# A change to a kernel

A Trainium2 kernel in raw Bass. Each change is traced through the code before it is run; then its result is given, and at the end why.

## The inputs

From the reference program:

~~~python
kernel_name = 'mk_hybrid_d1_jaxref_r8_65fd55'
~~~

The reference program's inputs, by name, type and shape:

~~~text
L0_attn_a_x: float32 [4, 1024, 128]
L0_attn_a_conv_w: float32 [128, 1, 4]
L0_attn_a_conv_b: float32 [128]
L0_attn_a_qk_w: float32 [256, 128]
L0_attn_a_v_w: float32 [256, 128]
L0_attn_a_g_w: float32 [256, 128]
L0_attn_a_g_b: float32 [256]
L0_attn_a_o_w: float32 [128, 256]
L0_attn_a_ln_g: float32 [128]
L0_attn_a_ln_b: float32 [128]
L0_attn_a_freqs: float32 [16, 16]
L0_attn_a_gamma: float32 [16, 1, 1]
L0_attn_b_Wq: float32 [128, 128]
L0_attn_b_Wk: float32 [128, 128]
L0_attn_b_Wv: float32 [128, 128]
L0_attn_b_Wo: float32 [128, 128]
L0_ffn_wqkv: float32 [2, 128, 1536]
L0_ffn_q_scale: float32 [2, 64]
L0_ffn_k_scale: float32 [2, 64]
L0_ffn_wo: float32 [2, 512, 128]
L0_ffn_ln_g: float32 [2, 128]
L0_ffn_ln_b: float32 [2, 128]
L0_ffn_w1: float32 [2, 128, 682]
L0_ffn_b1: float32 [2, 682]
L0_ffn_w2: float32 [2, 341, 128]
L0_ffn_b2: float32 [2, 128]
~~~

## The kernel

This version passes the check below. Parts that the changes do not touch are left out, as marked.

~~~python
import math
from contextlib import ExitStack
import concourse.bass as bass
from concourse import mybir
P = 128
NB, T = 4, 1024
NT = T // P
PAD = 4
EPS = 1e-5
F32 = mybir.dt.float32
BF16 = mybir.dt.bfloat16
ALU = mybir.AluOpType
ACT = mybir.ActivationFunctionType
AX_X = mybir.AxisListType.X
DEPTH = 2
NH, DH = 8, 64
INNER = NH * DH
NPAIR = NH // 2
WIN = 64
WK = P + WIN
HID_DIM = P * 4 * 2 // 3
NHC = 3
HC = -(-HID_DIM // NHC)
QUAD = 4
NQ = NH // QUAD
NSTEP = NB * NQ
LAG = 3
PR = 4
CT = 2
TABLES = CT + 1 + 10 * CT + 2
BH, BD = 16, 8
BG = 4
NG = NB * BH // BG
PARTS = 3
KS9 = PARTS * PARTS * BD
class Count:
    def __init__(self, sem, per, credit=0):
        self.sem, self.per, self.credit = sem, per, credit
    def at(self, g, k):
        return g * self.per + (self.credit + k)
def allocators(nc, ctx, prefix):
    def sb(name, shape, dt=F32):
        return ctx.enter_context(nc.sbuf_tensor(prefix + name, shape, dt))
    def ps(name, shape, dt=F32):
        return ctx.enter_context(nc.psum_tensor(prefix + name, shape, dt))
    def sem(name):
        return nc.alloc_semaphore(prefix + name)
    return sb, ps, sem
class Norm:
    def __init__(self, sem, keep, chunks, banks, dst, rs, sq):
        self.keep, self.chunks, self.banks = keep, chunks, banks
        self.dst, self.rs, self.sq = dst, rs, sq
        self.s_centred = sem("n_centred")
        self.s_squared = sem("n_squared")
        self.s_copied = sem("n_copied")
        self.s_var = sem("n_var")
        self.s_ln = sem("n_ln")
        self.s_rstd = sem("n_rstd")
        self.s_out = sem("n_out")
# ... lines 60 to 90 left out
    def vector(self, dve):
        for c in range(self.chunks):
            dve.wait_ge(self.s_centred, c + 1)
            dve.tensor_copy(self.dst(c), self.banks[c % 2][:, :]).then_inc(self.s_copied, 1)
        for c in range(self.chunks):
            dve.wait_ge(self.s_squared, self.chunks)
            dve.wait_ge(self.s_rstd, c + 1)
            dve.tensor_tensor(self.dst(c), self.dst(c), self.rs(c), ALU.mult).then_inc(self.s_out, 1)
def half_columns(buffer, pad=0):
    return lambda c: buffer[:, c // 2, pad + c % 2 * 512:pad + (c % 2 + 1) * 512]
def ffn_stage(nc, d, keep, stage):
    X, ident = keep["X"], keep["ident"]
    with nc.cleanup_on_exit(), ExitStack() as ctx:
        sb, ps, sem = allocators(nc, ctx, f"ffn{stage}_")
        Y = sb("Y", [P, 2, NB, PAD + T])
        U = sb("U", [P, NB, PAD + T])
# ... lines 107 to 111 left out
        COLS = sb("COLS", [P, 3])
        QS = sb("QS", [P, 2, DH])
# ... lines 114 to 116 left out
        RAW = sb("RAW", [P, 2, 2, NH, DH])
        SQ = sb("SQ", [P, 2, NH, DH])
        SS = sb("SS", [P, 2 * NH])
        SC = sb("SC", [P, 2, 2 * NH])
        RN = sb("RN", [P, 2, 2 * NH])
# ... lines 122 to 124 left out
        QK = sb("QK", [P, 2, NPAIR, P])
        QT = sb("QT", [P, 2, NPAIR, 2, P])
        KT = sb("KT", [P, NB, NPAIR, WK])
        Vcur = sb("Vcur", [P, NB, INNER])
        Voff = sb("Voff", [P, NB, INNER])
        NM = sb("NM", [P, PR, QUAD])
        DEN = sb("DEN", [P, PR, QUAD])
        RDEN = sb("RDEN", [P, PR, QUAD])
        PB = sb("PB", [P, PR, QUAD, P])
        PT = sb("PT", [P, 2, QUAD, P])
        OT = sb("OT", [P, NPAIR, NB, P])
        H2 = sb("H2", [P, NB, P])
        HC2, SQ2, RS, HN = (sb(name, [P, NB * P]) for name in ("HC2", "SQ2", "RS", "HN"))
        AG = sb("AG", [HC, 2, NHC, NB * P])
# ... lines 139 to 152 left out
        sumsq, clamped, rnorm = count("sumsq", NB, 1), count("clamped", NB, 1), count("rnorm", NB, 2)
# ... lines 154 to 162 left out
        MLP_MM = 3 + 2 * NHC + 1
# ... lines 164 to 169 left out
        PROJ_USE = [("q", 2), ("k", 2), ("v", 2), ("qt", 1), ("kt", 1)]
        def proj_use(kind, b):
            place = next(i for i, use in enumerate(PROJ_USE) if use[0] == kind)
            return len(PROJ_USE) * (b - PROJ_USE[place][1]) + place
        def proj_bank(kind, b):
            return proj_ps[proj_use(kind, b) % 2]
        def wait_proj_bank(pe, kind, b, g):
            step, place = divmod(proj_use(kind, b) - 2, len(PROJ_USE))
            was, ahead = PROJ_USE[place]
            c = step + ahead
            if was in "qk":
                pe.wait_ge(raw.sem, raw.at(g, 2 * c + 1 + "qk".index(was)))
            elif was == "v":
                pe.wait_ge(v_read.sem, v_read.at(g, c + 1))
            elif was == "qt":
                pe.wait_ge(qt.sem, qt.at(g, c + 1))
            else:
                pe.wait_ge(kt.sem, kt.at(g, c + 1))
        N_ATTN_LOADS, N_MLP_LOADS = 3, 5
        MLP_AT = {(1, 0): 0, (1, 1): 1, (2, 0): 2, (3, 0): 3, (3, 1): 4}
        MLP_LAST = 5
# ... lines 191 to 236 left out
        def cols(t, late=0):
            return bass.ds(t * P + (PAD - late), P)
        block = ctx.enter_context(nc.Block())
        @block.sync
        def _(sp):
            sp.dma_start(masks[:, :, :], d["band"]).then_inc(s_const, 16)
            with sp.Fori(0, DEPTH) as l:
                layer = bass.ds(l, 1)
                sp.wait_ge(v_proj.sem, v_proj.at(l * NT, 0))
                sp.wait_ge(rope_sum.sem, rope_sum.at(l * NT, 0))
                sp.dma_start(Wqkv[:, :, :], d["wqkv"][layer].rearrange("a k (c n) -> k (a c) n", c=3))\
                  .then_inc(s_attn_w, 16)
                sp.dma_start(QS[:, :, :], d["scales"][layer].broadcast_to([P, 2, DH])).then_inc(s_attn_w, 16)
                sp.dma_start(rope[:, :, :, :, :], d["rope"].rearrange("k p t c e -> p k t c e")).then_inc(s_attn_w, 16)
                sp.wait_ge(ynext.sem, ynext.at(l * NT - 1, 1))
                sp.dma_start(Wo[:, :, :], d["wo"][layer].rearrange("a (q k) n -> k (a q) n", k=P)).then_inc(s_mlp_w, 16)
                sp.dma_start(W1[:, :, :, :], d["w1"][layer].rearrange("a k h j n -> k (a h) j n")).then_inc(s_mlp_w, 16)
                sp.dma_start(B1[:, :, :], d["b1"][layer].rearrange("a n h j -> n (a h) j")).then_inc(s_mlp_w, 16)
                sp.dma_start(W2[:, :, :], d["w2"][layer].rearrange("a k j n -> k (a j) n")).then_inc(s_mlp_w, 16)
                sp.dma_start(COLS[:, :], d["columns"][layer].rearrange("a p n -> p (a n)")).then_inc(s_mlp_w, 16)
# ... lines 257 to 266 left out
            def enter(l):
                pe.wait_ge(s_attn_w, (l + 1) * (16 * N_ATTN_LOADS))
# ... lines 269 to 465 left out
        def _(dve):
            dve.memset(Y[:, :, :, 0:PAD], 0.0).then_inc(s_pads, 1)
            dve.memset(U[:, :, 0:PAD], 0.0).then_inc(s_pads, 1)
            norm.vector(dve)
            dve.wait_ge(s_zero, 4)
            dve.wait_ge(s_pads, 2)
            dve.wait_ge(norm.s_out, norm.chunks)
            for c in (sumsq, clamped, roped, qk, kt, gate, ynext):
                dve.sem_inc(c.sem, c.credit)
            def enter(l):
                dve.wait_ge(s_attn_w, (l + 1) * (16 * N_ATTN_LOADS))
                spread = lambda a: a.unsqueeze(1).broadcast_to([P, NT] + list(a.shape[1:]))
                dve.tensor_tensor(rope[:, 0, :, :, :], rope[:, 0, :, :, :], spread(QS[:, :, :]), ALU.mult)\
                   .then_inc(s_scaled, 1)
                for h in range(2):
                    a, b = slice(32 * h, 32 * h + 32), slice(32 - 32 * h, 64 - 32 * h)
                    dve.tensor_tensor(rope[:, 1, :, :, a], rope[:, 1, :, :, a], spread(QS[:, :, b]), ALU.mult)\
                       .then_inc(s_scaled, 1)
                dve.wait_ge(s_scaled, 3 * l + 3)
            def attention(name, n, g, t, l):
# ... lines 486 to 498 left out
                if name == "norms":
                    b = n
                    dve.wait_ge(raw.sem, raw.at(g, 2 * b + 2))
                    dve.wait_ge(clamped.sem, clamped.at(g, b))
                    dve.reduce_sum(SS[:, :], SQ[:, :, :, :].rearrange("p c h e -> p (c h) e"), AX_X)\
                       .then_inc(sumsq.sem, 1)
# ... lines 505 to 509 left out
                    dve.wait_ge(rnorm.sem, rnorm.at(g, b - 1))
                    dve.tensor_scalar(SC[:, b % 2, :], SS[:, :], 1e-24, None, ALU.max).then_inc(clamped.sem, 1)
                    for h in range(2):
                        a, c = slice(32 * h, 32 * h + 32), slice(32 - 32 * h, 64 - 32 * h)
# ... lines 514 to 546 left out
            def mlp(n, g, t, l):
                if n == 0:
                    dve.wait_ge(mlp_mm.sem, mlp_mm.at(g, 1))
                    dve.tensor_tensor(U[:, :, cols(t)], mlp_ps[0][:, :].rearrange("p (b c) -> p b c", b=NB),
                                      Y[:, bass.ds(l, 1), :, cols(t)].rearrange("p a b c -> p (a b) c"), ALU.add)\
                       .then_inc(u.sem, 1)
                if n == 1:
                    dve.wait_ge(mlp_mm.sem, mlp_mm.at(g, 2))
                    dve.tensor_copy(HC2[:, :], mlp_ps[1][:, :]).then_inc(centred.sem, 1)
                if n == 2:
# ... lines 557 to 560 left out
                    dve.wait_ge(hn.sem, hn.at(g, 1))
                    dve.tensor_scalar(HN[:, :], HN[:, :], COLS[:, 0:1], COLS[:, 1:2], ALU.mult, ALU.add)\
                       .then_inc(hn.sem, 1)
                if n in (3, 4):
                    for j in range(0, 1) if n == 3 else range(1, NHC):
                        dve.wait_ge(mlp_mm.sem, mlp_mm.at(g, 5 + 2 * j))
                        dve.tensor_scalar(AG[:, 1, j, :], mlp_ps[0][0:HC, :], B1[:, 1, j:j + 1], None, ALU.add)\
                           .then_inc(gate.sem, 1)
                if n == 4:
# ... lines 570 to 574 left out
                if n == 5:
                    other = l * -1 + 1
                    dve.wait_ge(mlp_mm.sem, mlp_mm.at(g, MLP_MM))
                    dve.scalar_tensor_tensor(
                        out=Y[:, bass.ds(other, 1), :, cols(t)].rearrange("p a b c -> p (a b) c"),
                        in0=mlp_ps[1][:, :].rearrange("p (b c) -> p b c", b=NB), scalar=COLS[:, 2:3],
                        in1=U[:, :, cols(t)], op0=ALU.add, op1=ALU.add).then_inc(ynext.sem, 1)
            later = {(2, 1) if part == 2 else at: part for at, part in MLP_AT.items()}
            groups(dve, enter, attention, quad, mlp, later)
            dve.wait_ge(ynext.sem, ynext.at(DEPTH * NT - 1, 1))
            for b in range(NB):
                dve.tensor_tensor(X[:, b * T:(b + 1) * T], X[:, b * T:(b + 1) * T], Y[:, 0, b, PAD:PAD + T], ALU.add)\
                   .then_inc(s_added, 1)
            dve.wait_ge(s_added, NB)
        @block.gpsimd
        def _(pool):
            pool.memset(QT[:, :, :, :, :], 0.0).then_inc(s_zero, 1)
            pool.memset(KT[:, :, :, :], 0.0).then_inc(s_zero, 1)
            pool.memset(Vcur[:, :, :], 0.0).then_inc(s_zero, 1)
            pool.memset(Voff[:, :, :], 0.0).then_inc(s_zero, 1)
            pool.memset(mhalf[:, :], -0.5).then_inc(s_half, 1)
            pool.wait_ge(s_half, 1)
            pool.sem_inc(rnorm.sem, rnorm.credit)
            pool.sem_inc(rope_sum.sem, rope_sum.credit)
            def attention(name, n, g, t, l):
                if name == "norms":
                    b = n
                    pool.wait_ge(clamped.sem, clamped.at(g, b + 1))
                    pool.tensor_tensor(RN[:, b % 2, :], SC[:, b % 2, :], mhalf[:, :], ALU.pow).then_inc(rnorm.sem, 1)
                if name == "sum":
                    b = n
                    pool.wait_ge(roped.sem, roped.at(g, b + 1))
                    pool.tensor_tensor(T1[:, b % 2, :, :, :], T1[:, b % 2, :, :, :], T2[:, b % 2, :, :, :], ALU.add)\
                        .then_inc(rope_sum.sem, 1)
            def quad(n, g, t, now, before):
                s = n - 1
                if now if s >= 0 else before:
                    pool.wait_ge(rden.sem, rden.at(g, s + 1))
                    pool.tensor_tensor(PB[:, s % PR, :, :], PB[:, s % PR, :, :],
                                       RDEN[:, s % PR, :].unsqueeze(2).broadcast_to([P, QUAD, P]), ALU.mult)\
                        .then_inc(normed.sem, 1)
            groups(pool, lambda l: None, attention, quad, None)
def attn_a_stage(nc, d, keep):
    X, ident = keep["X"], keep["ident"]
    with nc.cleanup_on_exit(), ExitStack() as ctx:
        sb, ps, sem = allocators(nc, ctx, "attn_a_")
        XIN = sb("XIN", [P, NB * NT, P])
        XN = sb("XN", [P, NB, PAD + T])
        Wq, Wv, Wg = sb("Wq", [P, CT, P]), sb("Wv", [P, CT, P]), sb("Wg", [P, CT, P])
        Wo = sb("Wo", [P, CT, P])
        heads16 = sb("heads16", [P, P])
# ... lines 626 to 630 left out
        ang = sb("ang", [P, T])
        cos = sb("cos", [P, CT, T])
        decay = sb("decay", [P, CT, T])
        rdecay = sb("rdecay", [P, CT, T])
# ... lines 635 to 637 left out
        XC = sb("XC", [P, T])
        SQ = sb("SQ", [P, T])
        RAW = sb("RAW", [P, T])
        RN = sb("RN", [P, T])
        Q = sb("Q", [P, PAD + T])
        A = sb("A", [P, T])
        G = sb("G", [P, T])
        M = sb("M", [P, T])
        OUT = sb("OUT", [P, CT, T])
        RS = sb("RS", [P, NB, T])
        bank = [ps(f"bank{i}", [P, 512]) for i in range(8)]
        norm = Norm(sem, keep, NB * T // 512, bank[0:4], dst=half_columns(XN, PAD),
                    rs=lambda c: XIN[:, 4 * c:4 * c + 4, :].rearrange("p t c -> p (t c)"),
                    sq=SQ[:, :].rearrange("p (a t) -> p a t", a=2))
        O = XIN
        end = Norm(lambda name: sem("end_" + name), keep, NB * T // 512, bank[0:4], dst=half_columns(XN, PAD),
                   rs=half_columns(RS), sq=SQ[:, :].rearrange("p (a t) -> p a t", a=2))
        qk_ps, ss_ps, v_ps, g_ps = (bank[2 * i:2 * i + 2] for i in range(4))
        s_x, s_w, s_xt, s_xe, s_zero, s_tab, s_gp, s_trig, s_sin = (
            sem(n) for n in ("x", "w", "xt", "xe", "zero", "tab", "gp", "trig", "sin"))
        count = lambda name, per, credit=0: Count(sem(name), per, credit)
        qk_mm, ss_mm, v_mm, g_mm = (count(n, 1, 1) for n in ("qk_mm", "ss_mm", "v_mm", "g_mm"))
        squared, copied, clamped, lnq, rnorm, gated = (
            count(n, 1, 1) for n in ("squared", "copied", "clamped", "lnq", "rnorm", "gated"))
        q_ready, kcos, decayed, av, avg, summed, scaled, out_ready = (
            count(n, 1, 1) for n in ("q_ready", "kcos", "decayed", "av", "avg", "summed", "scaled", "out_ready"))
        conv = count("conv", 4)
        o_mm, o_read = count("o_mm", 1, 1), count("o_read", 1, 1)
        s_gained, s_added = sem("gained"), sem("added")
        NWA = 14
        block = ctx.enter_context(nc.Block())
        @block.sync
        def _(sp):
            for b in range(NB):
                sp.dma_start(XIN[:, b * NT:(b + 1) * NT, :], d["x"][b].rearrange("(t p) c -> p t c", p=P)).then_inc(s_x, 16)
            for n in ("ident", "centre", "mean", "eps", "identb"):
                sp.dma_start(keep[n][:, :], d[n]).then_inc(s_x, 16)
        @block.gpsimd
        def _(pool):
            for dst, src in ((pos[:, :], d["pos"].broadcast_to([P, T])), (freqs[:, :], d["freqs"]),
                             (gamma[:, :], d["gamma"]), (cw[:, :], d["conv_w"]), (cb[:, :], d["conv_b"]),
                             (Wq[:, :, :], d["qk_wT"].rearrange("k (c n) -> k c n", c=CT)),
                             (heads16[:, :], d["heads16"]),
                             (Wv[:, :, :], d["v_wT"].rearrange("k (c n) -> k c n", c=CT)),
                             (Wg[:, :, :], d["g_wT"].rearrange("k (c n) -> k c n", c=CT)),
                             (Wo[:, :, :], d["o_wT"].rearrange("(c k) n -> k c n", c=CT)),
                             (gb[:, :], d["g_b"]), (lg[:, :], d["ln_g"]), (lb[:, :], d["ln_b"]),
                             (shift[:, :], d["shift"])):
                pool.dma_start(dst, src).then_inc(s_w, 16)
            pool.wait_ge(s_w, 16 * NWA)
            for c in (kcos, decayed):
                pool.sem_inc(c.sem, c.credit)
            pool.wait_ge(s_tab, TABLES)
            pool.wait_ge(s_sin, CT)
            with pool.Fori(0, NB) as b:
                for c in range(CT):
                    n = b * CT + c
                    pool.wait_ge(gated.sem, gated.at(n, 1))
                    pool.tensor_tensor(G[:, :], G[:, :], decay[:, c, :], ALU.mult).then_inc(decayed.sem, 1)
                    pool.wait_ge(q_ready.sem, q_ready.at(n, 1))
                    pool.wait_ge(summed.sem, summed.at(n, 0))
                    pool.tensor_tensor(A[:, :], cos[:, c, :], Q[:, PAD - 1:PAD - 1 + T], ALU.add)\
                        .then_inc(kcos.sem, 1)
        @block.tensor
        def _(pe):
            pe.wait_ge(s_x, 16 * 9)
            for c in range(NB * T // 512):
                if c >= 2:
                    pe.wait_ge(s_xe, c - 1)
                for i in range(4):
                    last = pe.transpose(bank[4 + c % 2][:, i * P:(i + 1) * P], XIN[:, 4 * c + i, :], ident[:, :])
                last.then_inc(s_xt, 1)
            norm.tensor(pe, lambda c: X[:, c * 512:(c + 1) * 512], lambda pe, c: pe.wait_ge(s_xe, c + 1))
            for c in (qk_mm, ss_mm, v_mm, g_mm, o_mm):
                pe.sem_inc(c.sem, c.credit)
            pe.wait_ge(s_w, 16 * NWA)
            pe.wait_ge(norm.s_out, norm.chunks)
            def product(banks, weights, source):
                for h in range(2):
                    last = pe.matmul(banks[h][:, :], weights, source[:, h * 512:(h + 1) * 512], start=True, stop=True)
                return last
            with pe.Fori(0, NB) as b:
                pe.wait_ge(conv.sem, conv.at(b, 4))
                for c in range(CT):
                    n = b * CT + c
                    if c == 0:
                        pe.wait_ge(o_read.sem, o_read.at(b, 0))
                    pe.wait_ge(copied.sem, copied.at(n, 0))
                    product(qk_ps, Wq[:, c, :], XC).then_inc(qk_mm.sem, 1)
                    pe.wait_ge(gated.sem, gated.at(n, 0))
                    product(g_ps, Wg[:, c, :], XC).then_inc(g_mm.sem, 1)
                    pe.wait_ge(av.sem, av.at(n, 0))
                    product(v_ps, Wv[:, c, :], XC).then_inc(v_mm.sem, 1)
                    pe.wait_ge(squared.sem, squared.at(n, 1))
                    pe.wait_ge(clamped.sem, clamped.at(n, 0))
                    product(ss_ps, heads16[:, :], SQ).then_inc(ss_mm.sem, 1)
                pe.wait_ge(out_ready.sem, out_ready.at(b * CT, CT))
                pe.wait_ge(copied.sem, copied.at(b * CT, CT))
                for h in range(2):
                    for c in range(CT):
                        last = pe.matmul(qk_ps[h][:, :], Wo[:, c, :], OUT[:, c, h * 512:(h + 1) * 512],
                                         start=(c == 0), stop=(c == CT - 1))
                last.then_inc(o_mm.sem, 1)
            pe.wait_ge(o_read.sem, o_read.at(NB - 1, 1))
            pe.wait_ge(clamped.sem, clamped.at(NB * CT, 0))
            end.tensor(pe, lambda c: O[:, 4 * c:4 * c + 4, :].rearrange("p t c -> p (t c)"))
        @block.scalar
        def _(act):
            for c in range(NB * T // 512):
                act.wait_ge(s_xt, c + 1)
                act.activation(X[:, c * 512:(c + 1) * 512], bank[4 + c % 2][:, :], ACT.Copy).then_inc(s_xe, 1)
            norm.scalar(act)
            for c in range(CT):
                act.wait_ge(s_trig, 6 * c + 6)
                act.activation(cos[:, c, :], cos[:, c, :], ACT.Sin).then_inc(s_sin, 1)
            for c in (squared, copied, lnq, rnorm, gated):
                act.sem_inc(c.sem, c.credit)
            act.wait_ge(s_w, 16 * NWA)
            def halves(dst, banks, func, **more):
                for h in range(2):
                    last = act.activation(dst[:, h * 512:(h + 1) * 512], banks[h][:, :], func, **more)
                return last
            with act.Fori(0, NB) as b:
                for c in range(CT):
                    n = b * CT + c
                    act.wait_ge(qk_mm.sem, qk_mm.at(n, 1))
                    act.wait_ge(ss_mm.sem, ss_mm.at(n, 0))
                    halves(SQ, qk_ps, ACT.Square).then_inc(squared.sem, 1)
                    act.wait_ge(q_ready.sem, q_ready.at(n, 0))
                    halves(RAW, qk_ps, ACT.Copy).then_inc(copied.sem, 1)
                    act.wait_ge(clamped.sem, clamped.at(n, 1))
                    act.activation(RN[:, :], RN[:, :], ACT.Ln, scale=float(2 ** 20)).then_inc(lnq.sem, 1)
                    act.wait_ge(lnq.sem, lnq.at(n, 1))
                    act.activation(RN[:, :], RN[:, :], ACT.Exp, scale=-0.5, bias=shift[:, :]).then_inc(rnorm.sem, 1)
                    act.wait_ge(g_mm.sem, g_mm.at(n, 1))
                    act.wait_ge(avg.sem, avg.at(n, 0))
                    halves(G, g_ps, ACT.Sigmoid, bias=gb[:, c:c + 1]).then_inc(gated.sem, 1)
            end.scalar(act)
        @block.vector
        def _(dve):
            dve.memset(XN[:, :, 0:PAD], 0.0)
            dve.memset(Q[:, 0:PAD], 0.0)
            dve.memset(ones[:, :], 1.0).then_inc(s_zero, 1)
            norm.vector(dve)
# ... lines 782 to 785 left out
            BIG = 1.5 * 2.0 ** 23
            k = 0
            for c in range(CT):
                ang_c = cos[:, c, :]
                def done(ins):
                    nonlocal k
                    k += 1
                    ins.then_inc(s_trig, 1)
                    dve.wait_ge(s_trig, k)
                dve.tensor_scalar(ang_c, pos[:, :], freqs[:, c:c + 1], None, ALU.mult).then_inc(s_tab, 1)
                dve.wait_ge(s_tab, c + 1)
                done(dve.tensor_scalar(turns[:, :], ang_c, 1 / (2 * math.pi), 0.25, ALU.mult, ALU.add))
                done(dve.tensor_scalar(turns[:, :], turns[:, :], BIG, None, ALU.add))
                done(dve.tensor_scalar(turns[:, :], turns[:, :], -BIG, None, ALU.add))
                dve.scalar_tensor_tensor(out=ang[:, :], in0=turns[:, :], scalar=-TURN1, in1=ang_c,
                                         op0=ALU.mult, op1=ALU.add).then_inc(s_zero, 1)
                dve.wait_ge(s_zero, 2 + 2 * c)
                dve.scalar_tensor_tensor(out=ang[:, :], in0=turns[:, :], scalar=-TURN2, in1=ang[:, :],
                                         op0=ALU.mult, op1=ALU.add).then_inc(s_zero, 1)
                dve.wait_ge(s_zero, 3 + 2 * c)
                done(dve.scalar_tensor_tensor(out=ang[:, :], in0=turns[:, :], scalar=-TURN3, in1=ang[:, :],
                                              op0=ALU.mult, op1=ALU.add))
                done(dve.tensor_scalar(ang[:, :], ang[:, :], math.pi / 2, 3.1415925, ALU.add, ALU.min))
                done(dve.tensor_scalar(ang_c, ang[:, :], -3.1415925, None, ALU.max))
            dve.tensor_copy(gpow[:, 0, :], gamma[:, :]).then_inc(s_gp, 1)
            for i in range(10):
                dve.wait_ge(s_gp, i + 1)
                dve.tensor_tensor(gpow[:, i + 1, :], gpow[:, i, :], gpow[:, i, :], ALU.mult).then_inc(s_gp, 1)
            dve.memset(decay[:, :, 0:1], 1.0).then_inc(s_tab, 1)
            at = CT + 1
            for i in range(10):
                n = 1 << i
                for c in range(CT):
                    dve.wait_ge(s_tab, at - c)
                    dve.tensor_scalar(decay[:, c, n:2 * n], decay[:, c, 0:n], gpow[:, i, c:c + 1], None, ALU.mult)\
                       .then_inc(s_tab, 1)
                    at += 1
            dve.wait_ge(s_tab, at)
            dve.tensor_scalar(rdecay[:, :, :], decay[:, :, :], 1e-6, None, ALU.add).then_inc(s_tab, 1)
            dve.wait_ge(s_tab, at + 1)
            dve.reciprocal(rdecay[:, :, :], rdecay[:, :, :]).then_inc(s_tab, 1)
            dve.wait_ge(s_tab, at + 2)
            assert at + 2 == TABLES
            for c in (clamped, q_ready, av, avg, summed, scaled, out_ready, o_read):
                dve.sem_inc(c.sem, c.credit)
            dve.wait_ge(norm.s_out, norm.chunks)
            with dve.Fori(0, NB) as b:
                tap = lambda j: XN[:, bass.ds(b, 1), PAD - 3 + j:PAD - 3 + j + T].rearrange("p a t -> p (a t)")
                dve.wait_ge(g_mm.sem, g_mm.at(b * CT, 0))
                dve.wait_ge(v_mm.sem, v_mm.at(b * CT, 0))
                dve.tensor_scalar(XC[:, :], tap(3), cw[:, 3:4], cb[:, :], ALU.mult, ALU.add).then_inc(conv.sem, 1)
                for j in range(3):
                    dve.wait_ge(conv.sem, conv.at(b, j + 1))
                    dve.scalar_tensor_tensor(out=XC[:, :], in0=tap(j), scalar=cw[:, j:j + 1], in1=XC[:, :],
                                             op0=ALU.mult, op1=ALU.add).then_inc(conv.sem, 1)
                for c in range(CT):
                    n = b * CT + c
                    dve.wait_ge(ss_mm.sem, ss_mm.at(n, 1))
                    for h in range(2):
                        last = dve.tensor_scalar(RN[:, h * 512:(h + 1) * 512], ss_ps[h][:, :], 1e-24, None, ALU.max)
                    last.then_inc(clamped.sem, 1)
                    dve.wait_ge(rnorm.sem, rnorm.at(n, 1))
                    dve.wait_ge(copied.sem, copied.at(n, 1))
                    dve.wait_ge(kcos.sem, kcos.at(n, 0))
                    dve.tensor_tensor(Q[:, PAD:PAD + T], RAW[:, :], RN[:, :], ALU.mult).then_inc(q_ready.sem, 1)
                    dve.wait_ge(kcos.sem, kcos.at(n, 1))
                    dve.wait_ge(v_mm.sem, v_mm.at(n, 1))
                    for h in range(2):
                        a = A[:, h * 512:(h + 1) * 512]
                        last = dve.tensor_tensor(a, v_ps[h][:, :], a, ALU.mult)
                    last.then_inc(av.sem, 1)
                    dve.wait_ge(av.sem, av.at(n, 1))
                    dve.wait_ge(decayed.sem, decayed.at(n, 1))
                    dve.tensor_tensor(A[:, :], A[:, :], G[:, :], ALU.mult).then_inc(avg.sem, 1)
                    dve.wait_ge(avg.sem, avg.at(n, 1))
                    dve.tensor_tensor_scan(M[:, :], ones[:, :], A[:, :], 0.0, ALU.mult, ALU.add)\
                       .then_inc(summed.sem, 1)
                    dve.wait_ge(summed.sem, summed.at(n, 1))
                    dve.tensor_tensor(M[:, :], M[:, :], rdecay[:, c, :], ALU.mult).then_inc(scaled.sem, 1)
                    dve.wait_ge(scaled.sem, scaled.at(n, 1))
                    dve.wait_ge(q_ready.sem, q_ready.at(n, 1))
                    if c == 0:
                        dve.wait_ge(o_mm.sem, o_mm.at(b, 0))
                    dve.tensor_tensor(OUT[:, c, :], M[:, :], Q[:, PAD:PAD + T], ALU.mult).then_inc(out_ready.sem, 1)
                dve.wait_ge(o_mm.sem, o_mm.at(b, 1))
                for h in range(2):
                    last = dve.tensor_copy(O[:, bass.ds(b * NT + 4 * h, 4), :].rearrange("p t c -> p (t c)"),
                                           qk_ps[h][:, :])
                last.then_inc(o_read.sem, 1)
            end.vector(dve)
            for c in range(end.chunks):
                dve.wait_ge(end.s_out, c + 1)
                x = X[:, c * 512:(c + 1) * 512]
                dve.scalar_tensor_tensor(out=x, in0=end.dst(c), scalar=lg[:, 0:1], in1=x,
                                         op0=ALU.mult, op1=ALU.add).then_inc(s_gained, 1)
                dve.wait_ge(s_gained, c + 1)
                dve.tensor_scalar(x, x, lb[:, :], None, ALU.add).then_inc(s_added, 1)
            dve.wait_ge(s_added, end.chunks)
def wait(eng, sem, value):
    if not isinstance(value, int) or value > 0:
        eng.wait_ge(sem, value)
def attn_b_stage(nc, d, keep):
    X = keep["X"]
    with nc.cleanup_on_exit(), ExitStack() as ctx:
        sb, ps, sem = allocators(nc, ctx, "attn_b_")
        XN = sb("XN", [P, NB, T])
        XB = sb("XB", [P, T])
        W = sb("W", [P, 4, P])
        Wv, Wo = sb("Wv", [P, P]), sb("Wo", [P, P])
        rope = sb("rope", [P, 4, T])
        causal = sb("causal", [P, 2, P], BF16)
        T1, T2 = sb("T1", [P, T]), sb("T2", [P, T])
        R = sb("R", [P, T])
        RP = sb("RP", [P, 2, PARTS, T], BF16)
        VB = sb("VB", [P, NG, NT, BG, BD + 1])
        VQ = sb("VQ", [P, BG, NT, BD + 1])
        QS = sb("QS", [KS9 + PARTS, BG, T], BF16)
        KS = sb("KS", [KS9 + PARTS, BG, T], BF16)
        ones = sb("ones", [PARTS, BG, T], BF16)
        NX = sb("NX", [P, 2, 2, NT])
        NM = sb("NM", [P, 2, NT])
        NP = sb("NP", [P, 2, PARTS, NT], BF16)
        NR = sb("NR", [P, 2, NT])
        zeros = sb("zeros", [P, NT])
        MT = sb("MT", [PARTS * NT, 2, P], BF16)
        PT = sb("PT", [P, 4, T])
        OS = sb("OS", [BD + 1, 2, T])
        OA = sb("OA", [P, 2, T])
        DA = sb("DA", [P, 2, T])
        DEN = sb("DEN", [P, NB * BH * T // P])
# ... lines 916 to 918 left out
        qk_dram = nc.dram_tensor("attn_b_qk_parts", (2, PARTS, NB * P, T), BF16, kind="Internal").ap()
        o_dram = nc.dram_tensor("attn_b_o", (NB * BH, BD + 1, T), F32, kind="Internal").ap()
        rden_dram = nc.dram_tensor("attn_b_rden", (P, NB * BH * T // P), F32, kind="Internal").ap()
# ... lines 922 to 924 left out
        count = lambda name, per: Count(sem(name), per)
        xb, ab_mm, v_mm = count("xb", 1), count("ab_mm", 4), count("v_mm", 1)
        turned, rsum, p1, r1, p2, p3 = (count("rotated", 4), count("rsum", 2), count("p1", 2), count("r1", 2),
                                        count("p2", 2), count("p3", 2))
        s_parts_out = [sem("q_out"), sem("k_out")]
        v_copied = count("v_copied", 1)
        UNITS = 13
        TURN = 3
# ... lines 933 to 938 left out
        s2_mm, probs, pv = count("s2_mm", NT * BG), count("probs", NT * BG), count("pv", NT * BG)
        vq, o_read = count("vq", BG), count("o_read", 2 * BG)
        s_back = [sem("back0"), sem("back1")]
        s_den = sem("den")
        s_rden, s_scaled, s_out_mm, s_added = sem("rden"), sem("scaled"), sem("out_mm"), sem("added")
        CHUNKS = [(i, c) for i in reversed(range(NT)) for c in range(i // 4 + 1)]
        SLOTS = [1, 1, 1, 1, 1, 1, 2, 2, 2, 1]
        assert len(CHUNKS) == UNITS - 1 and sum(SLOTS) == UNITS
        def over_groups(eng, step, last=NG):
            for h in range(BG):
                step(0, h, True, h >= 1, h >= 2)
            with eng.Fori(1, last) as n:
                for h in range(BG):
                    step(n, h, True, True, True)
        def over_sequences(eng, work):
            work(0)
            with eng.Fori(1, NB) as b:
                work(b)
        def chunk_keys(i, c):
            return c * 512, min((c + 1) * 512, (i + 1) * P)
        block = ctx.enter_context(nc.Block())
        @block.sync
        def _(sp):
            for i, n in enumerate(("WqT", "WqpT", "WkT", "WkpT")):
                sp.dma_start(W[:, i, :], d[n]).then_inc(s_w, 16)
            sp.dma_start(Wv[:, :], d["WvT"]).then_inc(s_w, 16)
            sp.dma_start(rope[:, :, :], d["rope"]).then_inc(s_w, 16)
            sp.dma_start(causal[:, :, :], d["causal"]).then_inc(s_w, 16)
            sp.dma_start(Wo[:, :], d["WoT"]).then_inc(s_w, 16)
            sp.wait_ge(s_set, 1)
            sp.dma_start(KS[KS9:KS9 + PARTS, :, :], ones[:, :, :]).then_inc(s_w, 16)
            def store_parts(b):
                for w in range(2):
                    sp.wait_ge(p3.sem, p3.at(b, w + 1))
                    sp.dma_start(qk_dram[w][:, bass.ds(b * P, P), :].rearrange("a c t -> c a t"), RP[:, w, :, :])\
                      .then_inc(s_parts_out[w], 16)
            over_sequences(sp, store_parts)
            for w in range(2):
                sp.wait_ge(s_parts_out[w], 16 * NB)
            def load(n, h):
                rows = bass.ds(n * (BG * BD) + h * BD, BD)
                for a in range(PARTS):
                    at = slice(a * PARTS * BD, (a + 1) * PARTS * BD)
                    q = qk_dram[0][a, rows, :].unsqueeze(0).broadcast_to([PARTS, BD, T])
                    k = qk_dram[1][:, rows, :]
                    sp.dma_start(QS[at, h, :], q).then_inc(s_load[h], 16)
                    sp.dma_start(KS[at, h, :], k).then_inc(s_load[h], 16)
            for h in range(BG):
                load(0, h)
            def step(n, h, s1, turn, s2, ahead=True):
                k = (h - 1) % BG
                if turn:
                    sp.wait_ge(s1_read.sem, s1_read.at(n, UNITS * h + TURN + 1))
                    sp.dma_start(QS[KS9:KS9 + PARTS, k, :], MT[:, k % 2, :]).then_inc(s_rows[k], 16)
                if s2:
                    k = (h - 2) % BG
                    if ahead:
                        sp.wait_ge(s2_mm.sem, s2_mm.at(n, NT * (h - 1)))
                        load(n + (h - 2 - k) // BG + 1, k)
                    sp.wait_ge(o_read.sem, o_read.at(n, 2 * (h - 1)))
                    sp.dma_start(o_dram[bass.ds(n * BG + h - 2, 1), :, :].rearrange("a e t -> (a e) t"),
                                 OS[:, h % 2, :]).then_inc(s_stored[h % 2], 16)
            over_groups(sp, step, NG - 1)
            for h in range(BG):
                step(NG - 1, h, True, True, True, ahead=h < 2)
            step(NG, 0, False, True, True, ahead=False)
            step(NG, 1, False, False, True, ahead=False)
            for i in range(2):
                sp.wait_ge(s_stored[i], 16 * NG * BG // 2)
            spread = lambda a: a.rearrange("a e (k t) -> a (e k) t", k=2)
            sp.dma_start(DEN[:, :], spread(o_dram[:, BD:BD + 1, :])).then_inc(s_den, 16)
            for b in range(2):
                sp.dma_start(OA[:, b, :], o_dram[b * BH:(b + 1) * BH, 0:BD, :]).then_inc(s_back[b], 16)
            sp.wait_ge(s_rden, 1)
            sp.dma_start(rden_dram, DEN[:, :]).then_inc(s_den, 16)
            sp.wait_ge(s_den, 32)
            for b in range(NB):
                if b >= 2:
                    sp.wait_ge(s_out_mm, b - 1)
                    sp.dma_start(OA[:, b % 2, :], o_dram[b * BH:(b + 1) * BH, 0:BD, :]).then_inc(s_back[b % 2], 16)
                rows = rden_dram[2 * b * BH:2 * (b + 1) * BH, :].rearrange("(a k) t -> a (k t)", k=2)
                sp.dma_start(DA[:, b % 2, :], rows.unsqueeze(1).broadcast_to([BH, BD, T])).then_inc(s_back[b % 2], 16)
        @block.tensor
        def _(pe):
# ... lines 1023 to 1025 left out
            def project(b):
# ... lines 1027 to 1034 left out
                for t in range(NT):
                    last = pe.matmul(s1_ps[t // 4][:, t % 4 * P:(t % 4 + 1) * P], XB[:, t * P:(t + 1) * P], Wv[:, :],
                                     start=True, stop=True)
                last.then_inc(v_mm.sem, 1)
            over_sequences(pe, project)
            pe.wait_ge(v_copied.sem, NB)
            pe.wait_ge(turned.sem, 4 * NB)
            def max_unit(n, h, u):
                i, c = CHUNKS[u if u < TURN else u - 1]
                lo, hi = chunk_keys(i, c)
                bank = s1_ps[(UNITS * h + u) % 2]
                wait(pe, s1_read.sem, s1_read.at(n, UNITS * h + u - 1))
                diagonal = hi == (i + 1) * P
                if diagonal:
                    pe.matmul(bank[:, hi - lo - P:hi - lo], keep["identb"][:, :], causal[:, 0, :], start=True,
                              stop=True)
                pe.matmul(bank[:, 0:hi - lo], QS[0:KS9, h, i * P:(i + 1) * P], KS[0:KS9, h, lo:hi],
                          start=not diagonal, stop=True, skip_group_check=True).then_inc(s1_mm.sem, 1)
            def turn_unit(n, h):
                bank = s1_ps[(UNITS * h + TURN) % 2]
                k = (h - 1) % BG
                wait(pe, s1_read.sem, s1_read.at(n, UNITS * h + TURN - 1))
                pe.wait_ge(parts.sem, parts.at(n, 4 * h))
                pe.matmul(bank[0:PARTS * NT, 0:P], NP[:, k % 2, :, :].rearrange("p a i -> p (a i)"),
                          keep["identb"][:, :], start=True, stop=True).then_inc(s1_mm.sem, 1)
# ... lines 1060 to 1072 left out
            def value_unit(n, h, j):
                k = (h - 2) % BG
                if j == 0:
                    wait(pe, o_read.sem, o_read.at(n, 2 * (h - 2)))
                    pe.wait_ge(vq.sem, vq.at(n, h - 1))
                pe.wait_ge(probs.sem, probs.at(n, NT * (h - 2) + j + 1))
                for half in range(j // 4, 2):
                    lo, hi = max(j * P, half * 512), (half + 1) * 512
                    last = pe.matmul(o_ps[half][0:BD + 1, lo - half * 512:512], VQ[:, k, j, :],
                                     PT[:, j % 4, lo - j * P:hi - j * P], start=(j == 0), stop=(j % 4 == 3),
                                     skip_group_check=True)
                last.then_inc(pv.sem, 1)
            def step(n, h, s1, turn, s2):
                if s1:
                    pe.wait_ge(s_load[h], 96 * (n + 1))
                elif h == 0:
                    pe.wait_ge(s1_read.sem, s1_read.at(n, 0))
                    pe.sem_inc(s1_mm.sem, TURN)
                u = 0
                for slot, units in enumerate(SLOTS):
                    if s2 and slot < NT:
                        exp_unit(n, h, slot)
                    for u in range(u, u + units):
                        if u == TURN:
                            if turn:
                                turn_unit(n, h)
                            elif s1:
                                pe.wait_ge(s1_read.sem, s1_read.at(n, u))
                                pe.sem_inc(s1_mm.sem, 1)
                        elif s1:
                            max_unit(n, h, u)
# ... lines 1104 to 1118 left out
        def _(act):
            norm.scalar(act)
            def split(b):
                for w in range(2):
                    act.wait_ge(rsum.sem, rsum.at(b, w + 1))
                    wait(act, s_parts_out[w], 16 * b)
                    act.activation(RP[:, w, 0, :], R[:, :], ACT.Copy).then_inc(p1.sem, 1)
                    act.wait_ge(r1.sem, r1.at(b, w + 1))
                    act.activation(RP[:, w, 1, :], R[:, :], ACT.Copy).then_inc(p2.sem, 1)
            over_sequences(act, split)
            def step(n, h, s1, turn, s2):
                if not s2:
                    return
                def copy_out(half):
                    act.wait_ge(pv.sem, pv.at(n, NT * (h - 2) + 4 * half + 4))
                    if half == 0:
                        wait(act, s_stored[h % 2], 32 * n + 16 * (h // 2 - 1))
                    act.activation(OS[:, h % 2, half * 512:(half + 1) * 512], o_ps[half][0:BD + 1, :], ACT.Copy)\
                       .then_inc(o_read.sem, 1)
                for j in range(NT):
                    width = T - j * P
                    act.wait_ge(s2_mm.sem, s2_mm.at(n, NT * (h - 2) + j + 1))
                    wait(act, pv.sem, pv.at(n, NT * (h - 2) + j - 3))
                    act.activation(PT[:, j % 4, 0:width], s2_ps[j % 2][:, 0:width], ACT.Exp).then_inc(probs.sem, 1)
                    if j == 6:
                        copy_out(0)
                copy_out(1)
            over_groups(act, step)
            step(NG, 0, False, True, True)
            step(NG, 1, False, False, True)
        @block.vector
        def _(dve):
# ... lines 1151 to 1156 left out
            def rotate(b):
                for w in range(2):
# ... lines 1159 to 1168 left out
                    wait(dve, p3.sem, p3.at(b, w))
                    dve.tensor_tensor(R[:, :], T1[:, :], T2[:, :], ALU.add).then_inc(rsum.sem, 1)
                    dve.wait_ge(p1.sem, p1.at(b, w + 1))
                    dve.wait_ge(rsum.sem, rsum.at(b, w + 1))
# ... lines 1173 to 1175 left out
                    dve.tensor_tensor(RP[:, w, 2, :], R[:, :], RP[:, w, 1, :], ALU.subtract).then_inc(p3.sem, 1)
                dve.wait_ge(v_mm.sem, v_mm.at(b, 1))
                for g in range(BH // BG):
                    for half in range(2):
# ... lines 1180 to 1232 left out
        def _(pool):
            pool.memset(VB[:, :, :, :, :], 1.0).then_inc(s_zeros, 1)
            pool.memset(zeros[:, :], 0.0).then_inc(s_zeros, 1)
            pool.wait_ge(norm.s_out, norm.chunks)
            def fetch(b):
                wait(pool, v_mm.sem, v_mm.at(b, 0))
                pool.tensor_copy(XB[:, :], XN[:, bass.ds(b, 1), :].rearrange("p a t -> p (a t)")).then_inc(xb.sem, 1)
            over_sequences(pool, fetch)
            pool.wait_ge(s_zeros, 2)
            def step(n, h, s1, turn, s2):
                i = h % 2
                pool.wait_ge(maxima.sem, maxima.at(n, h + 1))
                wait(pool, s1_mm.sem, s1_mm.at(n, UNITS * (h - 1) + TURN + 1))
                nm, nr = NM[:, i, :], NR[:, i, :]
                part = lambda a: NP[:, i, a, :]
                done = lambda k: pool.wait_ge(parts.sem, parts.at(n, 4 * h + k))
                pool.tensor_tensor(part(0), nm, zeros[:, :], ALU.add).then_inc(parts.sem, 1)
                done(1)
                pool.tensor_tensor(nr, nm, part(0), ALU.subtract).then_inc(parts.sem, 1)
                done(2)
                pool.tensor_tensor(part(1), nr, zeros[:, :], ALU.add).then_inc(parts.sem, 1)
                done(3)
                pool.tensor_tensor(part(2), nr, part(1), ALU.subtract).then_inc(parts.sem, 1)
            over_groups(pool, step)
def output_stage(nc, out, keep):
    X, ident = keep["X"], keep["ident"]
    with nc.cleanup_on_exit(), ExitStack() as ctx:
        sb, ps, sem = allocators(nc, ctx, "out_")
        O = sb("O", [P, NB * NT, P])
        bank = [ps(f"bank{i}", [P, 512]) for i in range(4)]
        s_turned, s_copied, s_stored = sem("turned"), sem("copied"), sem("stored")
        N = NB * NT // 4
        block = ctx.enter_context(nc.Block())
        @block.tensor
        def _(pe):
            for n in range(N):
                if n >= 4:
                    pe.wait_ge(s_copied, n - 3)
                for i in range(4):
                    at = (4 * n + i) * P
                    last = pe.transpose(bank[n % 4][:, i * P:(i + 1) * P], X[:, at:at + P], ident[:, :])
                last.then_inc(s_turned, 1)
        @block.vector
        def _(dve):
            for n in range(N):
                dve.wait_ge(s_turned, n + 1)
                dve.tensor_copy(O[:, 4 * n:4 * n + 4, :].rearrange("p t c -> p (t c)"), bank[n % 4][:, :])\
                   .then_inc(s_copied, 1)
        @block.sync
        def _(sp):
            for n in range(N):
                sp.wait_ge(s_copied, n + 1)
                b, t = n // 2, n % 2 * 4
                sp.dma_start(out[b, t * P:(t + 4) * P, :].rearrange("(t p) c -> p t c", p=P),
                             O[:, 4 * n:4 * n + 4, :]).then_inc(s_stored, 16)
            sp.wait_ge(s_stored, 16 * N)
def network(nc, d, out):
    part = lambda name: {k[len(name) + 1:]: v for k, v in d.items() if k.startswith(name + "_")}
    shared = part("shared")
    with ExitStack() as ctx:
        sb = lambda name, shape, dt=F32: ctx.enter_context(nc.sbuf_tensor(name, shape, dt))
        keep = {"X": sb("X", [P, NB * T]), "ident": sb("ident", [P, P]), "identb": sb("identb", [P, P], BF16),
                "mean": sb("mean", [P, P]), "centre": sb("centre", [P, P]), "eps": sb("eps", [P, 1])}
        attn_a_stage(nc, {**shared, **part("attn_a")}, keep)
        ffn_stage(nc, {**shared, **part("ffn")}, keep, 0)
        attn_b_stage(nc, {**shared, **part("attn_b")}, keep)
        ffn_stage(nc, {**shared, **part("ffn")}, keep, 1)
        output_stage(nc, out, keep)
def causal_masks(np):
    low = np.tril(np.ones((P, P), bool))
    return np.where(np.stack([low, low.T], 1), 0.0, -3e38)
def band_masks(np):
    q = np.arange(P)[:, None]
    k = np.arange(P)[None, :] - WIN + q // WIN * WIN
    m = np.repeat(np.where((k <= q) & (q <= k + WIN), 0.0, -3e38)[:, None, :], NT, 1)
    m[:, 0, :] = np.where(k >= 0, m[:, 0, :], -3e38)
    return m
def xpos_tables(np):
    half = np.arange(0, DH, 2, dtype=np.float32)
    inv_freq = np.float32(1.0) / np.float32(10000.0) ** (half / np.float32(DH))
    t = np.arange(T, dtype=np.float32)
    freqs = (t[:, None] * inv_freq[None, :]).astype(np.float64)
    base = ((half + np.float32(0.4 * DH)) / np.float32(1.4 * DH)).astype(np.float64)
    scale = base[None, :] ** ((t - T // 2) / (WIN // 2)).astype(np.float64)[:, None]
    out = np.zeros((2, T, 2, DH))
    for i, s in enumerate((8.0 * scale, 1.0 / scale)):
        out[0, :, i] = np.concatenate([np.cos(freqs) * s] * 2, 1)
        out[1, :, i] = np.concatenate([-np.sin(freqs) * s, np.sin(freqs) * s], 1)
    return out.reshape(2, NT, P, 2, DH).transpose(0, 2, 1, 3, 4).astype(np.float32)
def rope_tables(np):
    dim = np.arange(0, BD, 2, dtype=np.float32)
    inv_freq = np.float32(1.0) / np.float32(10000.0) ** (dim / np.float32(BD))
    angle = (np.arange(T, dtype=np.float32)[None, :] * inv_freq[:, None]).astype(np.float64)
    angle = np.tile(np.repeat(angle, 2, 0), (BH, 1))
    sign = np.where(np.arange(P) % 2, 1.0, -1.0)[:, None]
    cos, sin = np.cos(angle), np.sin(angle) * sign
    s = 1.0 / np.sqrt(np.float64(BD))
    return np.stack([cos * s, sin * s, cos, sin], 1).astype(np.float32)
def kernel(**inputs):
# ... lines 1332 to 1385 left out
    for name, value in arrays.items():
        feeds[f"in_{name}_dram"] = np.ascontiguousarray(value)
        d[name] = nc.dram_tensor(f"in_{name}_dram", value.shape, mybir.dt.from_np(value.dtype),
                                 kind="ExternalInput").ap()
    out = nc.dram_tensor("out_0_dram", (NB, T, P), F32, kind="ExternalOutput").ap()
# ... lines 1391 to 1393 left out
~~~

## The check

Each version is built for the chip and then run in the instruction-level simulator with its race detector on. The run must end, and the outputs must be finite and agree with the reference within bounds. A version can fail by a data race, a semaphore race, a deadlock, NaN or inf, wrong values, a read of memory that it has not written, or a refusal by the build. The simulator fills memory that was never written with NaN and refuses most reads of bytes that still belong to an earlier tile.

## Change 1, to the kernel above

~~~diff
--- before.py
+++ after.py
@@ -685,8 +685,7 @@
                              (shift[:, :], d["shift"])):
                 pool.dma_start(dst, src).then_inc(s_w, 16)
             pool.wait_ge(s_w, 16 * NWA)
-            for c in (kcos, decayed):
-                pool.sem_inc(c.sem, c.credit)
+            pool.sem_inc(decayed.sem, decayed.credit)
             pool.wait_ge(s_tab, TABLES)
             pool.wait_ge(s_sin, CT)
             with pool.Fori(0, NB) as b:
@@ -694,10 +693,6 @@
                     n = b * CT + c
                     pool.wait_ge(gated.sem, gated.at(n, 1))
                     pool.tensor_tensor(G[:, :], G[:, :], decay[:, c, :], ALU.mult).then_inc(decayed.sem, 1)
-                    pool.wait_ge(q_ready.sem, q_ready.at(n, 1))
-                    pool.wait_ge(summed.sem, summed.at(n, 0))
-                    pool.tensor_tensor(A[:, :], cos[:, c, :], Q[:, PAD - 1:PAD - 1 + T], ALU.add)\
-                        .then_inc(kcos.sem, 1)
         @block.tensor
         def _(pe):
             pe.wait_ge(s_x, 16 * 9)
@@ -726,11 +721,11 @@
                     product(qk_ps, Wq[:, c, :], XC).then_inc(qk_mm.sem, 1)
                     pe.wait_ge(gated.sem, gated.at(n, 0))
                     product(g_ps, Wg[:, c, :], XC).then_inc(g_mm.sem, 1)
-                    pe.wait_ge(av.sem, av.at(n, 0))
-                    product(v_ps, Wv[:, c, :], XC).then_inc(v_mm.sem, 1)
                     pe.wait_ge(squared.sem, squared.at(n, 1))
                     pe.wait_ge(clamped.sem, clamped.at(n, 0))
                     product(ss_ps, heads16[:, :], SQ).then_inc(ss_mm.sem, 1)
+                    pe.wait_ge(av.sem, av.at(n, 0))
+                    product(v_ps, Wv[:, c, :], XC).then_inc(v_mm.sem, 1)
                 pe.wait_ge(out_ready.sem, out_ready.at(b * CT, CT))
                 pe.wait_ge(copied.sem, copied.at(b * CT, CT))
                 for h in range(2):
@@ -826,7 +821,7 @@
             dve.reciprocal(rdecay[:, :, :], rdecay[:, :, :]).then_inc(s_tab, 1)
             dve.wait_ge(s_tab, at + 2)
             assert at + 2 == TABLES
-            for c in (clamped, q_ready, av, avg, summed, scaled, out_ready, o_read):
+            for c in (clamped, q_ready, kcos, av, avg, summed, scaled, out_ready, o_read):
                 dve.sem_inc(c.sem, c.credit)
             dve.wait_ge(norm.s_out, norm.chunks)
             with dve.Fori(0, NB) as b:
@@ -838,16 +833,24 @@
                     dve.wait_ge(conv.sem, conv.at(b, j + 1))
                     dve.scalar_tensor_tensor(out=XC[:, :], in0=tap(j), scalar=cw[:, j:j + 1], in1=XC[:, :],
                                              op0=ALU.mult, op1=ALU.add).then_inc(conv.sem, 1)
-                for c in range(CT):
-                    n = b * CT + c
+                def clamp(n):
                     dve.wait_ge(ss_mm.sem, ss_mm.at(n, 1))
                     for h in range(2):
                         last = dve.tensor_scalar(RN[:, h * 512:(h + 1) * 512], ss_ps[h][:, :], 1e-24, None, ALU.max)
                     last.then_inc(clamped.sem, 1)
+                clamp(b * CT)
+                for c in range(CT):
+                    n = b * CT + c
                     dve.wait_ge(rnorm.sem, rnorm.at(n, 1))
                     dve.wait_ge(copied.sem, copied.at(n, 1))
-                    dve.wait_ge(kcos.sem, kcos.at(n, 0))
+                    dve.wait_ge(out_ready.sem, out_ready.at(n, 0))
                     dve.tensor_tensor(Q[:, PAD:PAD + T], RAW[:, :], RN[:, :], ALU.mult).then_inc(q_ready.sem, 1)
+                    dve.wait_ge(q_ready.sem, q_ready.at(n, 1))
+                    dve.wait_ge(summed.sem, summed.at(n, 0))
+                    dve.tensor_tensor(A[:, :], cos[:, c, :], Q[:, PAD - 1:PAD - 1 + T], ALU.add)\
+                       .then_inc(kcos.sem, 1)
+                    if c + 1 < CT:
+                        clamp(n + 1)
                     dve.wait_ge(kcos.sem, kcos.at(n, 1))
                     dve.wait_ge(v_mm.sem, v_mm.at(n, 1))
                     for h in range(2):
~~~

### Trace

1. The hunks, in order, all in `attn_a_stage`.
 - Pool: `pool.sem_inc(decayed.sem, decayed.credit)` replaces the loop that also credited `kcos`.
 - Pool: the `q_ready` and `summed` waits and the `A = cos + Q` add (incrementing `kcos`) leave the loop.
 - PE: the `av` wait and the `v_ps` product (banks 4, 5) move after the `ss_ps` product (banks 2, 3).
 - DVE: `kcos` joins the credit list.
 - DVE: the clamp of `RN` becomes `clamp(n)`, called for `b * CT` before the loop and for `n + 1` inside it. The wait `kcos.at(n, 0)` before the write of `Q` becomes `out_ready.at(n, 0)`. The add into `A` arrives on DVE with waits on `q_ready` and `summed`.

2. Counts of `kcos`. `Count.at(g, k)` is `g + 1 + k` here. DVE now gives both the credit and every later increment. At n=0 the value is 1 before the add and 2 after it, and `kcos.at(0, 1)` = 2. At n=3 it is 5 after the add, and at n=7 it is 9; `at(7, 1)` = 9. The only printed waiter is DVE, and no Pool increment remains to mix with these. The count agrees.

3. Does DVE read `cos` before the Sin is done? The old reader waited `pool.wait_ge(s_sin, CT)`, which stays on Pool and no longer protects the reader. DVE has no printed wait on `s_sin`. One path left is `dve.wait_ge(rnorm.sem, rnorm.at(n, 1))`. At n=0 this needs 2: one from `act.sem_inc`, and one from the Exp into `RN`. Both Sin activations stand before that Exp in the ACT program, and the Trainium skill's PSUM page calls the ScalarE queue strict FIFO, with an engine-attached increment firing on completion. The credit alone gives 1, so it cannot satisfy the wait. The finished Exp therefore stands behind both finished Sins, including the one for c=1. The `rnorm` wait closes this, indirectly but on every trip.

4. Is `Q` complete, and are its pad columns written, at the add? The read covers `Q[:, 3:1027]`. Columns 4 onward come from the multiply that increments `q_ready`; `dve.wait_ge(q_ready.sem, q_ready.at(n, 1))` needs n+2, which means that write has landed. The VectorE page warns that a same-engine read after write needs a wait, and this is one. Column 3 comes from `dve.memset(Q[:, 0:PAD], 0.0)`, which precedes the `ones` memset that increments `s_zero`; DVE later waits `s_zero` at 2, reachable only with that increment plus the scalar_tensor_tensor one. Its bytes are written well before.

5. Can `Q` be overwritten too early? Its readers in iteration n-1 are the add and the OUT multiply, both now on DVE. `out_ready.at(n, 0)` is n+1: the credit plus n OUT multiplies. At n=0 it is 1, given by the credit. At n=2 it is 3, after OUT 0 and 1. The add of n-1 was already waited for by `kcos.at(n-1, 1)`. The dropped `kcos.at(n, 0)` is covered.

6. `A`'s reuse: the last reader of `A` in iteration n-1 is the scan, which increments `summed`. `summed.at(n, 0)` = n+1 includes the scan of n-1. The following in-place multiply waits `kcos.at(n, 1)`, so it reads the finished sum. Later steps on `A` keep `av`, `decayed` and `avg` waits.

7. `RN` under the early clamp. At c=0, `clamp(n + 1)` follows `q_ready.at(n, 1)`, so the multiply that reads `RN` has finished. ACT's Ln and Exp of n finished before `rnorm.at(n, 1)`. ACT touches `RN` again only after `clamped.at(n+1, 1)`. At c=1 no clamp is issued, and the next trip's `clamp(b * CT)` comes after that same waited multiply. Eight clamps occur over four trips, giving `clamped` = 9, which is `clamped.at(NB * CT, 0)` as PE asks at the end.

8. Does the early clamp deadlock? Take b=0, n=0, with DVE waiting `ss_mm.at(1, 1)` = 3 before it has done av 0. PE needs, for ss 1: v 0, waiting `av.at(0, 0)` = 1, the credit; qk 1, waiting `copied.at(1, 0)` = 2, already demanded by DVE; g 1, waiting `gated.at(1, 0)` = 2; then `squared.at(1, 1)` = 3 and `clamped.at(1, 0)` = 2.
 The sigmoid that raises `gated` needs `g_mm.at(0, 1)` and `avg.at(0, 0)` = 1, the credit. ACT then squares product 1 after `qk_mm.at(1, 1)` and `ss_mm.at(1, 0)`, both reachable. Only v 1 requires av 0, through `av.at(1, 0)` = 2, and it now stands after ss 1. Thus ss 1 is reached and DVE proceeds. The PE reorder is what opens this path.

9. A middle trip, b=2, n=4: `avg.at(4, 0)` = 5 counts four earlier gated products plus credit, all done in trips 0 and 1. `av.at(4, 0)` = 5 likewise. ss 5 again precedes v 5. In the last trip, n=6 calls clamp 7, n=7 calls none, and v 7 needs av 6, which follows clamp 7. No clamp asks for a ninth `ss_mm` product, so the end is clean too.

10. PSUM and operands. ss n+1 overwrites banks 2, 3 only after `clamped.at(n+1, 0)`, when clamp n has read them. v n+1 overwrites banks 4, 5 only after av n. Banks 0, 1 keep the `copied` wait. Could another engine share banks 2, 3 during the clamp? PE's next write there waits for that clamp, and ACT reads 0, 1, 6 and 7 in the loop. `SQ` is rewritten only after `ss_mm.at(n, 0)`.

11. `XC`, `G` and the end of each trip. Moving v last in an iteration leaves the next conv guarded: it waits `g_mm.at(b * CT, 0)` and `v_mm.at(b * CT, 0)`, so every earlier XC product is done, qk included by PE's in-order completion. The Pool multiply of `G` keeps `gated.at(n, 1)`; DVE keeps `decayed.at(n, 1)`; the next Sigmoid keeps `avg`. `Wo` still waits both `out_ready` and both `copied` values.

12. Legality of the new instruction: a fp32 VectorE `tensor_tensor` add, `cos` and `Q` both in SBUF from partition 0, output `A` of equal shape [128, 1024]. The two inputs share a quadrant, so the skill's hang rule for differing quadrants does not arise. Arithmetic is the same fp32 add, and nothing is allocated.

13. Weighing. No step left a fault. The riskiest new access is the DVE read of `cos` without its own `s_sin` wait, closed by `rnorm.at(n, 1)` and ACT's order; next is clamp n+1 ahead of av n, closed by moving the v product after ss. Lines 626-637 and 782-785 are unseen, as is the body of `Norm.scalar`/`Norm.tensor`, but the change does not touch them. The forecast is that the version runs to its end with matching outputs.

Verdict before the run: it passes the check (chance of passing: 94 in 100).

### Result

The version passed the check.

## Why change 1 passed

A near version deadlocked:

~~~text
DeadlockException: Deadlock detected!
simulate(): machine quiescent with 19 timeline(s) still parked — deadlock:
  Core 0: DVE waits for PE, PE waits for DVE.
  The program has branches, so an instruction said to be still to come may never run.
  Core 0: DVE is stuck at I-690 (TensorScalarPtr, kernel.py:839): attn_a_ss_mm (Sem124) is 2 and must be >= 3. PE I-221 (Matmult, kernel.py:712) adds 1 on each pass of its loop, and PE is stuck in that loop at I-229; 1 more instructio
~~~

From that version to this one:

~~~diff
--- before.py
+++ after.py
@@ -722,9 +722,9 @@
                     pe.wait_ge(gated.sem, gated.at(n, 0))
                     product(g_ps, Wg[:, c, :], XC).then_inc(g_mm.sem, 1)
-                    pe.wait_ge(av.sem, av.at(n, 0))
-                    product(v_ps, Wv[:, c, :], XC).then_inc(v_mm.sem, 1)
                     pe.wait_ge(squared.sem, squared.at(n, 1))
                     pe.wait_ge(clamped.sem, clamped.at(n, 0))
                     product(ss_ps, heads16[:, :], SQ).then_inc(ss_mm.sem, 1)
+                    pe.wait_ge(av.sem, av.at(n, 0))
+                    product(v_ps, Wv[:, c, :], XC).then_inc(v_mm.sem, 1)
                 pe.wait_ge(out_ready.sem, out_ready.at(b * CT, CT))
                 pe.wait_ge(copied.sem, copied.at(b * CT, CT))
~~~

The easiest break was the early `clamp(n + 1)`, which DVE now issues before `av` of n. For n=0 it waits `ss_mm.at(1, 1)` = 3, that is, the credit plus ss 0 and ss 1. PE must therefore reach ss 1 without `av` 0. It can, because `product(ss_ps, heads16[:, :], SQ)` now stands ahead of `pe.wait_ge(av.sem, av.at(n, 0))`.

The near version differs only in that order. There, at n=1, PE stops at `av.at(1, 0)` = 2, which needs `av` 0. DVE gives that only after `clamp(1)`, and `clamp(1)` needs the ss 1 product that PE has not reached. The message shows this state: DVE is stuck with `attn_a_ss_mm` "is 2 and must be >= 3", and "DVE waits for PE, PE waits for DVE". What PE waits for is cut off in the message; with `attn_a_ss_mm` at 2 PE stands between ss 0 and ss 1, where `av` is the only wait on a DVE count that is not yet met.

The rule comes from the code: engine streams run in order, so a wait placed ahead of the product another engine needs closes a cycle when that wait needs an increment which the other engine gives only after it has the product. The moved read of `cos` is kept safe by `rnorm.at(n, 1)`, whose Exp follows both Sins on ACT.

The trace in hindsight. The forecast was right. Step 8 decided it: it ran n=0 and n=1 with the true values (`ss_mm` 3, `av` 1 and 2, `squared` 3, `clamped` 2) and said that "The PE reorder is what opens this path", which the near run confirms. The one slip is in step 13, which calls lines 626-637 unseen although 631 to 634 are printed. In the simulator the result settles the doubts over `cos` without `s_sin`, `Q` reuse and `RN` reuse. Step 13 also names the unseen `Norm` bodies. It ranks the `cos` read above the clamp order, while the near run's failure was the clamp order. On a chip: not run.

To carry over. When a consumer's wait is hoisted ahead of its own engine's earlier increments, walk the producer's in-order stream for the next index and check that no wait before the needed product depends on an increment the consumer now gives later.
